# A change to a kernel

A Trainium2 kernel in raw Bass. Each change is traced through the code before it is run; then its result is given, and at the end why.

## The reference

~~~python
import numpy as np
import jax
import jax.numpy as jnp
def _softmax(x, axis=-1):
    return jax.nn.softmax(x, axis=axis)
def _gelu(x):
    return jax.nn.gelu(x, approximate=True)
def _silu(x):
    return jax.nn.silu(x)
def _sigmoid(x):
    return jax.nn.sigmoid(x)
def _layernorm(x, axis=-1, eps=1e-05):
    m = jnp.mean(x, axis=axis, keepdims=True)
    v = jnp.var(x, axis=axis, keepdims=True)
    return (x - m) / jnp.sqrt(v + eps)
def _scatter_add(tgt, idx, src, axis=0):
    return tgt.at[idx].add(src)
def _segment_sum(src, seg, n):
    return jax.ops.segment_sum(src, seg, n)
kernel_name = 'mk_adj_preln_d1_adj_r2_ef0f2d'
def setup_inputs(seed: int=0):
    np.random.seed(seed)
    _w = jnp.asarray
    def _rec_inputs():
        import jax
        import jax.numpy as jnp
        _gk = jax.random.key(seed)
        x = -0.0005207 + 1.001 * jax.random.normal(jax.random.fold_in(_gk, 1), (8192, 128), jnp.float32)
        _w = (1.0 + jnp.arange(8192, dtype=jnp.float32)) ** (-0.5)
        _w = _w / _w.mean()
        _pij = jnp.clip(0.000244141 * _w[:, None] * _w[None, :], 0.0, 1.0)
        _a = jax.random.uniform(jax.random.fold_in(_gk, 2), (8192, 8192)) < _pij
        _a = jnp.logical_or(_a, jnp.eye(8192, dtype=bool))
        _af = _a.astype(jnp.float32)
        _af = _af * jax.random.uniform(jax.random.fold_in(_gk, 3), (8192, 8192), jnp.float32, 0.05, 1)
        adj = _af
        return (x, adj)
    x, adj = _rec_inputs()
    def _L0_gnn_setup():
        import jax, jax.numpy as jnp
        import numpy as np
        ALPHA = 0.1
        N, F = (8192, 128)
        key = jax.random.key(seed)
        k1, k2, k3 = jax.random.split(key, 3)
        x = jax.random.normal(k1, (N, F), dtype=jnp.float32)
        adj = jax.random.uniform(k2, (N, N), dtype=jnp.float32)
        h = jax.random.normal(k3, (N, F), dtype=jnp.float32)
        return {'x': x, 'adj': adj, 'h': h}
    _L0_gnn_all = _L0_gnn_setup()
    _L0_gnn_in = {k: v for k, v in _L0_gnn_all.items() if k in ('h',)}
    del _L0_gnn_all
    return {'x': x, 'adj': adj, 'L0_gnn_h': _L0_gnn_in['h']}
def reference(x, adj, L0_gnn_h):
    import jax
    import jax.numpy as jnp
    def _L0_gnn_ref(x, adj, h):
        import jax, jax.numpy as jnp
        import numpy as np
        ALPHA = 0.1
        N, F = (8192, 128)
        return (1.0 - ALPHA) * (adj @ x) + ALPHA * h
    h = jnp.maximum(_layernorm(x, axis=-1), 0.0)
    x = x + _L0_gnn_ref(h, adj, L0_gnn_h)
    return x
_drawn_inputs = setup_inputs
def setup_inputs(seed=0):
    import zlib
    import numpy as np
    out = dict(_drawn_inputs(seed))
    spreads = {}
    factors = {}
    for name, (base, spread) in spreads.items():
        noise = np.random.default_rng([zlib.crc32(name.encode()), seed]).standard_normal(out[name].shape)
        drawn = base * np.exp(spread * noise) if base else spread * noise
        out[name] = jnp.asarray(drawn.astype(out[name].dtype))
    for name, factor in factors.items():
        out[name] = (out[name] * factor).astype(out[name].dtype)
    return out
~~~

## The kernel

This version passes the check below.

~~~python
from contextlib import ExitStack
import concourse.bass as bass
from concourse import mybir
F32 = mybir.dt.float32
F32R = mybir.dt.float32r
ALU = mybir.AluOpType
ACT = mybir.ActivationFunctionType
ALPHA = 0.1
EPS = 1e-05
P = 128
BM = 512
TILES_U = 4
TILES_G = 8
WIDE = 3
RING = 8
X_RING = 4
PLAIN = (0, 4, 8, 15, 25, 32, 36, 46, 50, 57)
PLAIN_AHEAD = (1, 1, 1, 0, 1, 0, 0, 1, 0, 1, 1, 0, 0, 1, 1, 0, 1, 0)
SPLIT = tuple(k for k in range(64) if k not in PLAIN)
CHUNKS = len(SPLIT) // WIDE
FIRST = 11
POOLED = (5, 8, 11, 14, 17)
EARLY_AT = (0, 6, 12, 20, 0, 6, 13, 20)
EARLY_FREE = (0, 0, 0, 0, 2, 6, 6, 8)
EARLY = 27
XADD = 1
SLOTS = 2
PARTS = 3
ROWS = 3
HALF = 4096.0
BELOW = 1.0 - 2.0 ** -13
def first_tile(c):
    return SPLIT[c * WIDE]
def plains_ahead(c):
    return range(sum(PLAIN_AHEAD[:c]), sum(PLAIN_AHEAD[:c + 1]))
def last_chunk(u):
    return max(min(c for c in range(CHUNKS) if first_tile(c) <= k < first_tile(c) + WIDE or
                   k in [PLAIN[p] for n in range(c + 1) for p in plains_ahead(n)])
               for k in range(u * TILES_U, (u + 1) * TILES_U))
def gnn_layer(nc, adj_t, x_t, h_t, out_t):
    GROUPS, F = x_t.shape[0], x_t.shape[1]
    BLOCKS, UNITS = adj_t.shape[0], adj_t.shape[1]
    KT = GROUPS * TILES_G
    BT = BM // P
    LAPS = UNITS // RING
    N_SPLIT = len(SPLIT)
    SPLIT_AT = [sum(k < g * TILES_G for k in SPLIT) for g in range(GROUPS + 1)]
    PLAIN_FIRST = first_tile(FIRST)
    assert F == P and UNITS * TILES_U == KT == len(PLAIN) + N_SPLIT and BLOCKS * BT == KT and UNITS % RING == 0
    assert TILES_G == 2 * TILES_U == 2 * BT and CHUNKS % SLOTS == CHUNKS % PARTS == 0
    assert SPLIT == tuple(k for c in range(CHUNKS) for k in range(first_tile(c), first_tile(c) + WIDE))
    assert all(first_tile(c) // (RING * TILES_U) == (first_tile(c) + WIDE - 1) // (RING * TILES_U)
               for c in range(CHUNKS)) and sum(PLAIN_AHEAD) == len(PLAIN)
    def chunk(i, c):
        return (i - 1) * CHUNKS + (CHUNKS - FIRST + c)
    def reused(i, c, slots=SLOTS):
        return not (isinstance(i, int) and i == 0 and c < FIRST + slots)
    def pooled(i, c):
        late = sum(n >= FIRST for n in POOLED)
        return (i - 1) * len(POOLED) + (late + sum(n < c for n in POOLED))
    def unit_landed(i, u):
        return i * (16 * LAPS) + 16 * (u // RING + 1)
    with ExitStack() as ctx:
        def sb(name, shape, dt=F32):
            return ctx.enter_context(nc.sbuf_tensor(name, shape, dt))
        def sem(name):
            return ctx.enter_context(nc.semaphore(name))
        room = sb("room", [P, X_RING * TILES_G // BT, BM])
        plain_h = sb("plain_h", [P, len(PLAIN), F])
        h1_sb = sb("h1_sb", [P, N_SPLIT, F], F32R)
        h2_sb = sb("h2_sb", [P, N_SPLIT, F], F32R)
        e_sb = sb("e_sb", [P, N_SPLIT, F], F32R)
        adj_sb = sb("adj_sb", [P, RING * TILES_U, BM])
        early_h = sb("early_h", [P, EARLY, F])
        a1_sb = sb("a1_sb", [P, PARTS, WIDE, BM], F32R)
        a2_sb = sb("a2_sb", [P, SLOTS, WIDE, BM], F32R)
        d_sb = sb("d_sb", [P, SLOTS, WIDE, BM], F32R)
        touch = sb("touch", [P, BT])
        identity = sb("identity", [P, P])
        stats = sb("stats", [P, TILES_G, 6])
        mean2 = sb("mean2", [P, TILES_G])
        shift = sb("shift", [P, 2, TILES_G])
        gap = sb("gap", [P, TILES_G])
        gap2 = sb("gap2", [P, TILES_G])
        spread = sb("spread", [P, TILES_G])
        within = sb("within", [P, TILES_G])
        var = sb("var", [P, TILES_G])
        std = sb("std", [P, TILES_G])
        rough = sb("rough", [P, TILES_G])
        square = sb("square", [P, TILES_G])
        error = sb("error", [P, TILES_G])
        rstd = sb("rstd", [P, 2, TILES_G])
        large = ctx.enter_context(nc.psum_tensor("large", [P, BM], F32))
        small = ctx.enter_context(nc.psum_tensor("small", [P, BM], F32))
        lead = ctx.enter_context(nc.psum_tensor("lead", [P, SLOTS * WIDE, BM], F32R))
        def rows(g, k):
            return lead[:, (g + 1) % ROWS * 2 + k // BT, k % BT * F:(k % BT + 1) * F].bitcast(F32)
        base_sb, xrow_sb, out_sb = room[:, 0, :], room[:, 1, :], room[:, 2, :]
        def x_tile(g, k):
            return room[:, g % X_RING * 2 + k // BT, k % BT * P:(k % BT + 1) * P]
        def unsplit(k):
            if k in PLAIN:
                return plain_h[:, PLAIN.index(k), :]
            g = k // TILES_G
            return early_h[:, EARLY_AT[g] + SPLIT.index(k) - SPLIT_AT[g], :]
        def group_of(part, g):
            return part[:, SPLIT_AT[g]:SPLIT_AT[g + 1], :]
        def unsplit_of(g):
            return early_h[:, EARLY_AT[g]:EARLY_AT[g] + SPLIT_AT[g + 1] - SPLIT_AT[g], :]
        def adj_of(c, t0=0, t1=None):
            at = first_tile(c) % (RING * TILES_U)
            return adj_sb[:, at + t0:at + (WIDE if t1 is None else t1), :]
        def lead_of(c, t0=0, t1=None):
            at = c % SLOTS * WIDE
            return lead[:, at + t0:at + (WIDE if t1 is None else t1), :]
        begin_loaded = sem("begin_loaded")
        x_loaded = [sem(f"x_loaded{g}") for g in range(GROUPS)]
        first_loaded = [sem(f"first_loaded{t}") for t in range(TILES_U - 1)]
        adj_loaded = [sem(f"adj_loaded{j}") for j in range(RING)]
        rows_ready = sem("rows_ready")
        cleared = sem("cleared")
        identity_ready = sem("identity_ready")
        base_loaded = sem("base_loaded")
        unit_used = sem("unit_used")
        ln_step = sem("ln_step")
        stats_ready = sem("stats_ready")
        var_ready = sem("var_ready")
        std_ready = sem("std_ready")
        rstd_ready = sem("rstd_ready")
        scale_ready = sem("scale_ready")
        h_ready = sem("h_ready")
        h1_ready = sem("h1_ready")
        h2_ready = sem("h2_ready")
        e_ready = sem("e_ready")
        h_split = sem("h_split")
        lead_ready = sem("lead_ready")
        a1_ready = sem("a1_ready")
        a1_pool = sem("a1_pool")
        a1_used = sem("a1_used")
        a2_dve = sem("a2_dve")
        a2_pool = sem("a2_pool")
        a2_used = sem("a2_used")
        d_ready = sem("d_ready")
        d_used = sem("d_used")
        base_summed = sem("base_summed")
        out_summed = sem("out_summed")
        large_taken = sem("large_taken")
        out_ready = sem("out_ready")
        stored = sem("stored")
        block = ctx.enter_context(nc.Block())
        @block.sync
        def _(sp):
            def load_x(g):
                if g >= X_RING:
                    sp.wait_ge(rows_ready, (g - X_RING + 1) * (TILES_G // BT))
                at = g % X_RING * 2
                sp.dma_start(room[:, at:at + 2, :], x_t[g]).then_inc(x_loaded[g], 16)
            def load_unit(i, u):
                at = u % RING * TILES_U
                if isinstance(i, int) and i == 0 and u == 0:
                    for t in range(TILES_U - 1):
                        sp.dma_start(adj_sb[:, t, :], adj_t[0, 0, :, t, :]).then_inc(first_loaded[t], 16)
                    sp.dma_start(adj_sb[:, TILES_U - 1, :],
                                 adj_t[0, 0, :, TILES_U - 1, :]).then_inc(adj_loaded[0], 16)
                    return
                sp.dma_start(adj_sb[:, at:at + TILES_U, :], adj_t[i, u]).then_inc(adj_loaded[u % RING], 16)
            def load_base(i, group, half):
                sp.dma_start(base_sb, h_t[i]).then_inc(base_loaded, 16)
                sp.dma_start(xrow_sb, x_t[group, :, half * BM:(half + 1) * BM]).then_inc(base_loaded, 16)
            def wait_for_room(i, u):
                j, v = (i, u - RING) if u >= RING else (i - 1, u + UNITS - RING)
                if isinstance(j, int) and j == 0 and (v + 1) * TILES_U <= PLAIN_FIRST:
                    sp.wait_ge(unit_used, v + 1)
                else:
                    sp.wait_ge(a2_used, chunk(j, last_chunk(v)) + 1)
            def store(i):
                sp.wait_ge(out_summed, i)
                sp.dma_start(out_t[i - 1], out_sb).then_inc(stored, 16)
            sp.dma_start(room[:, 0, :], x_t[0, :, 0:BM]).then_inc(begin_loaded, 16)
            sp.dma_start(room[:, 1, :], x_t[0, :, BM:2 * BM]).then_inc(x_loaded[0], 16)
            for u in range(UNITS):
                if u >= RING:
                    wait_for_room(0, u)
                load_unit(0, u)
                if u + 1 < GROUPS:
                    load_x(u + 1)
            sp.wait_ge(rows_ready, GROUPS * (TILES_G // BT))
            load_base(0, 0, 0)
            def load_block_unit(i, u, group, half):
                wait_for_room(i, u)
                load_unit(i, u)
                if u == RING + 4:
                    store(i)
                    load_base(i, group, half)
            for u in range(UNITS):
                load_block_unit(1, u, 0, 1)
            with sp.Fori(1, BLOCKS // 2) as pair:
                for u in range(UNITS):
                    load_block_unit(pair * 2, u, pair, 0)
                for u in range(UNITS):
                    load_block_unit(pair * 2 + 1, u, pair, 1)
            sp.wait_ge(out_ready, BLOCKS)
            sp.dma_start(out_t[BLOCKS - 1], out_sb).then_inc(stored, 16)
            sp.wait_ge(stored, 16 * (BLOCKS + 1))
        @block.gpsimd
        def _(pool):
            nc.gpsimd.memset(identity[:, :], 0.0).then_inc(cleared, 1)
            pool.wait_ge(cleared, 1)
            nc.gpsimd.affine_select(out=identity[:, :], in_=identity[:, :], compare_op=ALU.not_equal, fill=1.0,
                                    base=0, pattern=[[-1, P]], channel_multiplier=1).then_inc(identity_ready, 1)
            def scaled_cross_h(g):
                part = group_of(e_sb, g)
                pool.wait_ge(h2_ready, g + 1)
                nc.gpsimd.tensor_tensor(part, group_of(h2_sb, g).bitcast(F32), group_of(h1_sb, g).bitcast(F32),
                                        ALU.subtract).then_inc(e_ready, 1)
                pool.wait_ge(e_ready, g + 1)
                nc.gpsimd.tensor_scalar(part, part.bitcast(F32), HALF, 1.0, ALU.mult, ALU.mult).then_inc(h_split, 1)
            def landed(i, c):
                u0, u1 = first_tile(c) // TILES_U, (first_tile(c) + 1) // TILES_U
                pool.wait_ge(adj_loaded[u0 % RING], unit_landed(i, u0))
                if u1 > u0:
                    pool.wait_ge(adj_loaded[u1 % RING], unit_landed(i, u1))
            def leading_part(c):
                nc.gpsimd.tensor_scalar(a1_sb[:, c % PARTS, 0:2, :], adj_of(c, 0, 2), BELOW, 1.0,
                                        ALU.mult, ALU.mult).then_inc(a1_pool, 1)
            def trailing_parts(i, c):
                n, t0 = chunk(i, c), 2 if c in POOLED else 1
                if c + 1 in POOLED:
                    landed(i, c + 1)
                pool.wait_ge(a1_ready, n + 1)
                if reused(i, c):
                    pool.wait_ge(a2_used, n - SLOTS + 1)
                nc.gpsimd.tensor_tensor(a2_sb[:, c % SLOTS, t0:WIDE, :], adj_of(c, t0),
                                        a1_sb[:, c % PARTS, t0:WIDE, :].bitcast(F32),
                                        ALU.subtract).then_inc(a2_pool, 1)
                if c + 1 in POOLED:
                    leading_part(c + 1)
                if c == XADD and not (isinstance(i, int) and i == 0):
                    pool.wait_ge(base_loaded, i * 32)
                    pool.wait_ge(out_ready, i)
                    nc.gpsimd.tensor_tensor(out_sb, out_sb, xrow_sb, ALU.add).then_inc(out_summed, 1)
            for g in range(GROUPS):
                scaled_cross_h(g)
            if FIRST in POOLED:
                landed(0, FIRST)
                leading_part(FIRST)
            for c in range(FIRST, CHUNKS):
                trailing_parts(0, c)
            with pool.Fori(1, BLOCKS) as i:
                for c in range(CHUNKS):
                    trailing_parts(i, c)
        @block.tensor
        def _(pe):
            def turn(g):
                pe.wait_ge(begin_loaded if g == 0 else x_loaded[g], 16)
                if g >= ROWS:
                    pe.wait_ge(h_ready, (g - ROWS + 1) * TILES_G)
                for k in range(TILES_G):
                    if g == 0 and k == TILES_G // 2:
                        pe.wait_ge(x_loaded[0], 16)
                    mm = nc.tensor.transpose(rows(g, k), x_tile(g, k), identity[:, :])
                    if k % BT == BT - 1:
                        mm.then_inc(rows_ready, 1)
            def early_products(k0, k1):
                for k in range(k0, k1):
                    if k < TILES_U:
                        pe.wait_ge(first_loaded[k] if k < TILES_U - 1 else adj_loaded[0], 16)
                    pe.wait_ge(h_ready, k + 1)
                    mm = nc.tensor.matmul(large[:, :], unsplit(k), adj_sb[:, k % (RING * TILES_U), :],
                                          start=(k == 0), stop=False)
                    if k % TILES_U == TILES_U - 1:
                        mm.then_inc(unit_used, 1)
            def plain_product(i, p):
                k = PLAIN[p]
                pe.wait_ge(adj_loaded[k // TILES_U % RING], unit_landed(i, k // TILES_U))
                nc.tensor.matmul(large[:, :], plain_h[:, p, :], adj_sb[:, k % (RING * TILES_U), :],
                                 start=(p == 0), stop=False)
            def cross_products(i, c):
                pe.wait_ge(d_ready, chunk(i, c) + 1)
                for t in range(WIDE):
                    mm = nc.tensor.matmul(large[:, :], e_sb[:, c * WIDE + t, :], d_sb[:, c % SLOTS, t, :],
                                          start=False, stop=(c == CHUNKS - 1 and t == WIDE - 1))
                mm.then_inc(d_used, 1)
            def leading_products(i, c, first):
                pe.wait_ge(a1_ready, chunk(i, c) + 1)
                for t in reversed(range(WIDE)):
                    if t == 1 and c in POOLED:
                        pe.wait_ge(a1_pool, pooled(i, c) + 1)
                    mm = nc.tensor.matmul(small[:, :], h1_sb[:, c * WIDE + t, :], a1_sb[:, c % PARTS, t, :],
                                          start=(first and t == WIDE - 1), stop=False)
                mm.then_inc(a1_used, 1)
            def trailing_products(i, c):
                pe.wait_ge(a2_dve, chunk(i, c) + 1)
                pe.wait_ge(a2_pool, chunk(i, c) + 1)
                for t in range(WIDE):
                    mm = nc.tensor.matmul(small[:, :], h2_sb[:, c * WIDE + t, :], a2_sb[:, c % SLOTS, t, :],
                                          start=False, stop=(c == CHUNKS - 1 and t == WIDE - 1))
                mm.then_inc(a2_used, 1)
            def warm(count):
                for _ in range(count):
                    nc.tensor.matmul(small[:, 0:P], identity[:, :], identity[:, :], start=True, stop=True)
            pe.wait_ge(identity_ready, 1)
            warm(4)
            turn(0)
            warm(10)
            early_products(0, TILES_U // 2)
            turn(1)
            early_products(TILES_U // 2, TILES_U)
            turn(2)
            for u in range(1, (PLAIN_FIRST + TILES_U - 1) // TILES_U):
                pe.wait_ge(adj_loaded[u % RING], 16 * (u // RING + 1))
                early_products(u * TILES_U, min((u + 1) * TILES_U, PLAIN_FIRST))
                if u + 2 < GROUPS:
                    turn(u + 2)
            for c in range(FIRST, CHUNKS):
                g = (first_tile(c) + WIDE - 1) // TILES_G
                if c == FIRST or g != (first_tile(c - 1) + WIDE - 1) // TILES_G:
                    pe.wait_ge(h_split, g + 1)
                for p in plains_ahead(c):
                    if PLAIN[p] >= PLAIN_FIRST:
                        plain_product(0, p)
                cross_products(0, c)
                leading_products(0, c, c == FIRST)
                trailing_products(0, c)
            with pe.Fori(1, BLOCKS) as i:
                for c in range(CHUNKS):
                    if c == 0:
                        pe.wait_ge(large_taken, i)
                    for p in plains_ahead(c):
                        plain_product(i, p)
                    cross_products(i, c)
                    if c == 0:
                        pe.wait_ge(out_ready, i)
                    leading_products(i, c, c == 0)
                    trailing_products(i, c)
        @block.scalar
        def _(act):
            act.dma_start(touch[:, :], adj_t[0, 0, :, 0, 0:BT]).then_inc(stored, 16)
            def deviation(n, k0=0, k1=TILES_G):
                act.wait_ge(var_ready, n + 1)
                nc.scalar.activation(std[:, k0:k1], var[:, k0:k1], ACT.Sqrt,
                                     scale=(1.0 - ALPHA) ** -2).then_inc(std_ready, 1)
            def normalise(g, k0, k1):
                for k in range(k0, k1):
                    nc.scalar.activation(unsplit(g * TILES_G + k), rows(g, k), ACT.Relu,
                                         scale=rstd[:, g % 2, k:k + 1],
                                         bias=shift[:, g % 2, k:k + 1]).then_inc(h_ready, 1)
            def leading_h(g):
                act.wait_ge(h_ready, g * TILES_G + TILES_G)
                nc.scalar.activation(group_of(h1_sb, g), unsplit_of(g), ACT.Copy,
                                     scale=BELOW / HALF).then_inc(h1_ready, 1)
            deviation(0, 0, BT)
            act.wait_ge(scale_ready, 1)
            normalise(0, 0, BT)
            deviation(1, BT, TILES_G)
            act.wait_ge(scale_ready, 2)
            normalise(0, BT, TILES_G)
            deviation(2)
            leading_h(0)
            for g in range(1, GROUPS):
                if EARLY_FREE[g]:
                    act.wait_ge(unit_used, EARLY_FREE[g])
                act.wait_ge(scale_ready, g + 2)
                normalise(g, 0, TILES_G - 2)
                if g < GROUPS - 1:
                    deviation(g + 2)
                normalise(g, TILES_G - 2, TILES_G)
                leading_h(g)
            def leading_part(i, c):
                n = chunk(i, c)
                u0, u1 = first_tile(c) // TILES_U, (first_tile(c) + WIDE - 1) // TILES_U
                act.wait_ge(adj_loaded[u0 % RING], unit_landed(i, u0))
                if u1 > u0:
                    act.wait_ge(adj_loaded[u1 % RING], unit_landed(i, u1))
                if reused(i, c):
                    act.wait_ge(a2_dve, n - SLOTS + 1)
                nc.scalar.activation(lead_of(c), adj_of(c), ACT.Copy, scale=BELOW).then_inc(lead_ready, 1)
                if reused(i, c, PARTS):
                    act.wait_ge(a1_used, n - PARTS + 1)
                    act.wait_ge(a2_pool, n - PARTS + 1)
                t0 = 2 if c in POOLED else 0
                nc.scalar.activation(a1_sb[:, c % PARTS, t0:WIDE, :], adj_of(c, t0), ACT.Copy,
                                     scale=BELOW).then_inc(a1_ready, 1)
            for c in range(FIRST, CHUNKS):
                if c == FIRST:
                    act.wait_ge(h_ready, KT)
                leading_part(0, c)
            with act.Fori(1, BLOCKS) as i:
                for c in range(CHUNKS):
                    leading_part(i, c)
        @block.vector
        def _(dve):
            STEPS = 5
            def statistics(g, k):
                if k % BT == 0:
                    dve.wait_ge(rows_ready, g * (TILES_G // BT) + (k // BT + 1))
                done = nc.vector.bn_stats(stats[:, k, :], rows(g, k))
                if k == TILES_G - 1 or (g == 0 and k == BT - 1):
                    done.then_inc(stats_ready, 1)
            def sums(n, k0=0, k1=TILES_G):
                s = stats[:, k0:k1, :]
                dve.wait_ge(stats_ready, n + 1)
                nc.vector.tensor_tensor(gap[:, k0:k1], s[:, :, 1], s[:, :, 4], ALU.subtract)
                nc.vector.tensor_tensor(spread[:, k0:k1], s[:, :, 2], s[:, :, 5], ALU.add)
                nc.vector.tensor_tensor(mean2[:, k0:k1], s[:, :, 1], s[:, :, 4], ALU.add).then_inc(ln_step, 1)
            def variance(n, k0=0, k1=TILES_G):
                dve.wait_ge(ln_step, n * STEPS + 1)
                nc.vector.tensor_scalar(within[:, k0:k1], spread[:, k0:k1], 1.0 / F, EPS, ALU.mult, ALU.add)
                nc.vector.scalar_tensor_tensor(gap2[:, k0:k1], gap[:, k0:k1], 0.25, gap[:, k0:k1],
                                               ALU.mult, ALU.mult).then_inc(ln_step, 1)
                dve.wait_ge(ln_step, n * STEPS + 2)
                nc.vector.tensor_tensor(var[:, k0:k1], within[:, k0:k1], gap2[:, k0:k1],
                                        ALU.add).then_inc(var_ready, 1)
            def inverse(g, n, k0=0, k1=TILES_G):
                ahead = 1 <= g < GROUPS - 1
                dve.wait_ge(std_ready, n + 1)
                nc.vector.reciprocal(rough[:, k0:k1], std[:, k0:k1]).then_inc(ln_step, 1)
                if ahead:
                    for k in range(BT):
                        statistics(g + 1, k)
                dve.wait_ge(ln_step, n * STEPS + 3)
                nc.vector.tensor_tensor(square[:, k0:k1], rough[:, k0:k1], rough[:, k0:k1],
                                        ALU.mult).then_inc(ln_step, 1)
                if ahead:
                    statistics(g + 1, BT)
                dve.wait_ge(ln_step, n * STEPS + 4)
                nc.vector.scalar_tensor_tensor(error[:, k0:k1], square[:, k0:k1], -0.5 * (1.0 - ALPHA) ** -2, var[:, k0:k1],
                                               ALU.mult, ALU.mult).then_inc(ln_step, 1)
                if ahead:
                    statistics(g + 1, BT + 1)
                dve.wait_ge(ln_step, n * STEPS + 5)
                if g >= 2:
                    dve.wait_ge(h_ready, (g - 1) * TILES_G)
                nc.vector.scalar_tensor_tensor(rstd[:, g % 2, k0:k1], error[:, k0:k1], 1.5, rough[:, k0:k1],
                                               ALU.add, ALU.mult).then_inc(rstd_ready, 1)
                if ahead:
                    statistics(g + 1, BT + 2)
                dve.wait_ge(rstd_ready, n + 1)
                nc.vector.scalar_tensor_tensor(shift[:, g % 2, k0:k1], mean2[:, k0:k1], -0.5,
                                               rstd[:, g % 2, k0:k1], ALU.mult, ALU.mult).then_inc(scale_ready, 1)
                if ahead:
                    statistics(g + 1, BT + 3)
            def trailing_h(g):
                dve.wait_ge(h1_ready, g + 1)
                nc.vector.scalar_tensor_tensor(group_of(h2_sb, g), group_of(h1_sb, g).bitcast(F32), -HALF,
                                               unsplit_of(g), ALU.mult, ALU.add).then_inc(h2_ready, 1)
            def add_large(i):
                dve.wait_ge(base_loaded, i * 32)
                dve.wait_ge(d_used, chunk(i, 0))
                nc.vector.scalar_tensor_tensor(base_sb, base_sb, ALPHA, large[:, :],
                                               ALU.mult, ALU.add).then_inc(large_taken, 1)
            def add_small(i):
                dve.wait_ge(large_taken, i)
                dve.wait_ge(a2_used, chunk(i, 0))
                dve.wait_ge(stored, i * 16)
                nc.vector.scalar_tensor_tensor(out_sb, small[:, :], HALF + 1.0, base_sb,
                                               ALU.mult, ALU.add).then_inc(out_ready, 1)
            def add_last():
                dve.wait_ge(base_loaded, BLOCKS * 32)
                nc.vector.scalar_tensor_tensor(base_sb, base_sb, ALPHA, xrow_sb,
                                               ALU.mult, ALU.add).then_inc(base_summed, 1)
                dve.wait_ge(base_summed, 1)
                dve.wait_ge(d_used, chunk(BLOCKS, 0))
                nc.vector.tensor_tensor(base_sb, large[:, :], base_sb, ALU.add).then_inc(large_taken, 1)
            def trailing_parts(i, c, between=None):
                n = chunk(i, c)
                dve.wait_ge(lead_ready, n + 1)
                if reused(i, c):
                    dve.wait_ge(d_used, n - SLOTS + 1)
                nc.vector.scalar_tensor_tensor(d_sb[:, c % SLOTS, 0:WIDE, :], lead_of(c).bitcast(F32),
                                               1.0 + 1.0 / HALF, adj_of(c),
                                               ALU.mult, ALU.subtract).then_inc(d_ready, 1)
                if between is not None:
                    between(i)
                if reused(i, c):
                    dve.wait_ge(a2_used, n - SLOTS + 1)
                t1 = 2 if c in POOLED else 1
                nc.vector.tensor_tensor(a2_sb[:, c % SLOTS, 0:t1, :], adj_of(c, 0, t1),
                                        lead_of(c, 0, t1).bitcast(F32), ALU.subtract).then_inc(a2_dve, 1)
            for k in range(BT):
                statistics(0, k)
            sums(0, 0, BT)
            variance(0, 0, BT)
            statistics(0, BT)
            inverse(0, 0, 0, BT)
            for k in range(BT + 1, TILES_G):
                statistics(0, k)
            sums(1, BT, TILES_G)
            variance(1, BT, TILES_G)
            inverse(0, 1, BT, TILES_G)
            for k in range(TILES_G):
                statistics(1, k)
            sums(2)
            variance(2)
            for g in range(1, GROUPS):
                inverse(g, g + 1)
                if g < GROUPS - 1:
                    sums(g + 2)
                trailing_h(g - 1)
                if g < GROUPS - 1:
                    variance(g + 2)
            trailing_h(GROUPS - 1)
            for c in range(FIRST, CHUNKS):
                trailing_parts(0, c)
            with dve.Fori(1, BLOCKS) as i:
                for c in range(CHUNKS):
                    trailing_parts(i, c, add_large if c == 0 else None)
                    if c == 0:
                        add_small(i)
            add_last()
            add_small(BLOCKS)
def kernel(x, adj, L0_gnn_h):
    import numpy as np
    import concourse.bacc as bacc
    from concourse.bass_utils import run_bass_kernel_spmd
    x, adj, h = (np.asarray(a) for a in (x, adj, L0_gnn_h))
    N, F = x.shape
    blocks, units = N // BM, N // (P * TILES_U)
    def transposed(a, rows):
        return np.ascontiguousarray(a.reshape(-1, rows, F).transpose(0, 2, 1))
    arrays = {
        "adj_t": np.ascontiguousarray(adj.reshape(blocks, BM, units, TILES_U, P).transpose(0, 2, 4, 3, 1)),
        "x_t": transposed(x, TILES_G * P),
        "h_t": transposed(h, BM),
    }
    nc = bacc.Bacc("TRN2", target_bir_lowering=False, num_devices=1,
                   dynamic_dma_scratch_size=1024)
    args = [nc.dram_tensor(name, a.shape, F32, kind="ExternalInput").ap() for name, a in arrays.items()]
    out = nc.dram_tensor("out_t", (blocks, F, BM), F32, kind="ExternalOutput").ap()
    gnn_layer(nc, *args, out)
    r = run_bass_kernel_spmd(nc, [arrays], core_ids=[0])
    return np.ascontiguousarray(r.results[0]["out_t"].transpose(0, 2, 1).reshape(N, F))
~~~

## The check

Each version is built for the chip and then run in the instruction-level simulator with its race detector on. The run must end, and the outputs must be finite and agree with the reference within bounds. A version can fail by a data race, a semaphore race, a deadlock, NaN or inf, wrong values, a read of memory that it has not written, or a refusal by the build. The simulator fills memory that was never written with NaN and refuses most reads of bytes that still belong to an earlier tile.

## Change 1, to the kernel above

~~~diff
--- before.py
+++ after.py
@@ -78,20 +78,18 @@
         touch = sb("touch", [P, BT])
         identity = sb("identity", [P, P])
         stats = sb("stats", [P, TILES_G, 6])
-        mean2 = sb("mean2", [P, TILES_G])
         shift = sb("shift", [P, 2, TILES_G])
         gap = sb("gap", [P, TILES_G])
         gap2 = sb("gap2", [P, TILES_G])
         spread = sb("spread", [P, TILES_G])
-        within = sb("within", [P, TILES_G])
         var = sb("var", [P, TILES_G])
         std = sb("std", [P, TILES_G])
-        rough = sb("rough", [P, TILES_G])
-        square = sb("square", [P, TILES_G])
+        lever = sb("lever", [P, TILES_G])
         error = sb("error", [P, TILES_G])
         rstd = sb("rstd", [P, 2, TILES_G])
         large = ctx.enter_context(nc.psum_tensor("large", [P, BM], F32))
         small = ctx.enter_context(nc.psum_tensor("small", [P, BM], F32))
+        mean2, within, rough = [small[:, 3 * P + n * TILES_G:3 * P + (n + 1) * TILES_G] for n in range(3)]
         lead = ctx.enter_context(nc.psum_tensor("lead", [P, SLOTS * WIDE, BM], F32R))
         def rows(g, k):
             return lead[:, (g + 1) % ROWS * 2 + k // BT, k % BT * F:(k % BT + 1) * F].bitcast(F32)
@@ -132,6 +130,7 @@
         h1_ready = sem("h1_ready")
         h2_ready = sem("h2_ready")
         e_ready = sem("e_ready")
+        e_last = sem("e_last")
         h_split = sem("h_split")
         lead_ready = sem("lead_ready")
         a1_ready = sem("a1_ready")
@@ -210,10 +209,13 @@
                                     base=0, pattern=[[-1, P]], channel_multiplier=1).then_inc(identity_ready, 1)
             def scaled_cross_h(g):
                 part = group_of(e_sb, g)
-                pool.wait_ge(h2_ready, g + 1)
-                nc.gpsimd.tensor_tensor(part, group_of(h2_sb, g).bitcast(F32), group_of(h1_sb, g).bitcast(F32),
-                                        ALU.subtract).then_inc(e_ready, 1)
-                pool.wait_ge(e_ready, g + 1)
+                if g < GROUPS - 1:
+                    pool.wait_ge(h2_ready, g + 1)
+                    nc.gpsimd.tensor_tensor(part, group_of(h2_sb, g).bitcast(F32), group_of(h1_sb, g).bitcast(F32),
+                                            ALU.subtract).then_inc(e_ready, 1)
+                    pool.wait_ge(e_ready, g + 1)
+                else:
+                    pool.wait_ge(e_last, 1)
                 nc.gpsimd.tensor_scalar(part, part.bitcast(F32), HALF, 1.0, ALU.mult, ALU.mult).then_inc(h_split, 1)
             def landed(i, c):
                 u0, u1 = first_tile(c) // TILES_U, (first_tile(c) + 1) // TILES_U
@@ -239,11 +241,11 @@
                     pool.wait_ge(base_loaded, i * 32)
                     pool.wait_ge(out_ready, i)
                     nc.gpsimd.tensor_tensor(out_sb, out_sb, xrow_sb, ALU.add).then_inc(out_summed, 1)
-            for g in range(GROUPS):
+            landed(0, FIRST)
+            for g in range(GROUPS - 1):
                 scaled_cross_h(g)
-            if FIRST in POOLED:
-                landed(0, FIRST)
-                leading_part(FIRST)
+            leading_part(FIRST)
+            scaled_cross_h(GROUPS - 1)
             for c in range(FIRST, CHUNKS):
                 trailing_parts(0, c)
             with pool.Fori(1, BLOCKS) as i:
@@ -298,7 +300,7 @@
                 mm.then_inc(a2_used, 1)
             def warm(count):
                 for _ in range(count):
-                    nc.tensor.matmul(small[:, 0:P], identity[:, :], identity[:, :], start=True, stop=True)
+                    nc.tensor.matmul(large[:, 0:P], identity[:, :], identity[:, :], start=True, stop=True)
             pe.wait_ge(identity_ready, 1)
             warm(4)
             turn(0)
@@ -408,6 +410,7 @@
                 nc.vector.tensor_scalar(within[:, k0:k1], spread[:, k0:k1], 1.0 / F, EPS, ALU.mult, ALU.add)
                 nc.vector.scalar_tensor_tensor(gap2[:, k0:k1], gap[:, k0:k1], 0.25, gap[:, k0:k1],
                                                ALU.mult, ALU.mult).then_inc(ln_step, 1)
+            def variance_sum(n, k0=0, k1=TILES_G):
                 dve.wait_ge(ln_step, n * STEPS + 2)
                 nc.vector.tensor_tensor(var[:, k0:k1], within[:, k0:k1], gap2[:, k0:k1],
                                         ALU.add).then_inc(var_ready, 1)
@@ -419,12 +422,12 @@
                     for k in range(BT):
                         statistics(g + 1, k)
                 dve.wait_ge(ln_step, n * STEPS + 3)
-                nc.vector.tensor_tensor(square[:, k0:k1], rough[:, k0:k1], rough[:, k0:k1],
+                nc.vector.tensor_tensor(lever[:, k0:k1], rough[:, k0:k1], var[:, k0:k1],
                                         ALU.mult).then_inc(ln_step, 1)
                 if ahead:
                     statistics(g + 1, BT)
                 dve.wait_ge(ln_step, n * STEPS + 4)
-                nc.vector.scalar_tensor_tensor(error[:, k0:k1], square[:, k0:k1], -0.5 * (1.0 - ALPHA) ** -2, var[:, k0:k1],
+                nc.vector.scalar_tensor_tensor(error[:, k0:k1], lever[:, k0:k1], -0.5 * (1.0 - ALPHA) ** -2, rough[:, k0:k1],
                                                ALU.mult, ALU.mult).then_inc(ln_step, 1)
                 if ahead:
                     statistics(g + 1, BT + 1)
@@ -444,6 +447,10 @@
                 dve.wait_ge(h1_ready, g + 1)
                 nc.vector.scalar_tensor_tensor(group_of(h2_sb, g), group_of(h1_sb, g).bitcast(F32), -HALF,
                                                unsplit_of(g), ALU.mult, ALU.add).then_inc(h2_ready, 1)
+            def cross_h():
+                g = GROUPS - 1
+                nc.vector.scalar_tensor_tensor(group_of(e_sb, g), group_of(h1_sb, g).bitcast(F32), -(HALF + 1.0),
+                                               unsplit_of(g), ALU.mult, ALU.add).then_inc(e_last, 1)
             def add_large(i):
                 dve.wait_ge(base_loaded, i * 32)
                 dve.wait_ge(d_used, chunk(i, 0))
@@ -481,25 +488,30 @@
                 statistics(0, k)
             sums(0, 0, BT)
             variance(0, 0, BT)
+            variance_sum(0, 0, BT)
             statistics(0, BT)
             inverse(0, 0, 0, BT)
             for k in range(BT + 1, TILES_G):
                 statistics(0, k)
             sums(1, BT, TILES_G)
             variance(1, BT, TILES_G)
+            variance_sum(1, BT, TILES_G)
             inverse(0, 1, BT, TILES_G)
             for k in range(TILES_G):
                 statistics(1, k)
             sums(2)
             variance(2)
+            variance_sum(2)
             for g in range(1, GROUPS):
                 inverse(g, g + 1)
                 if g < GROUPS - 1:
                     sums(g + 2)
+                    variance(g + 2)
                 trailing_h(g - 1)
                 if g < GROUPS - 1:
-                    variance(g + 2)
+                    variance_sum(g + 2)
             trailing_h(GROUPS - 1)
+            cross_h()
             for c in range(FIRST, CHUNKS):
                 trailing_parts(0, c)
             with dve.Fori(1, BLOCKS) as i:
~~~

### Trace

1. The hunks, in order.
 - Hunk 1 drops the SBUF tensors `mean2`, `within`, `rough` and `square`, adds `lever`, and makes the first three columns 384..407 of PSUM tensor `small`.
 - Hunk 2 adds semaphore `e_last`.
 - Hunk 3 makes the pool's last group wait on `e_last` and skip the subtract.
 - Hunk 4 moves `landed(0, FIRST)` to the front of the pool queue, and `leading_part(FIRST)` before the last `scaled_cross_h`.
 - Hunk 5 moves `warm` from `small` to `large`.
 - Hunks 6 and 7 split `variance_sum` off `variance` and replace `square` by `lever`.
 - Hunk 8 adds `cross_h`, which writes `e_sb` group 7 from DVE.
 - Hunk 9 places the new calls.

2. Operand legality of the new PSUM views. The Trainium skill's PSUM page allows a VectorE instruction at most one PSUM tensor input; a second reads as zeros. Going through them:
 - `mean2` is written from two SBUF `stats` views.
 - `within` is written from SBUF `spread`.
 - `var` reads `within` (PSUM) and `gap2` (SBUF).
 - `rough` is written from `std` (SBUF).
 - `lever` reads `rough` (PSUM) and `var` (SBUF).
 - `error` reads `lever` (SBUF) and `rough` (PSUM).
 - `rstd` reads `error` (SBUF) and `rough` (PSUM).
 - `shift` reads `mean2` (PSUM) and `rstd` (SBUF).

 The old form `square = rough * rough` would have had two PSUM inputs; it is gone. All writes are fp32, and the columns end at 408 of 512. Slicing a view again is already done by `s = stats[...]` followed by `s[:, :, 1]`. No operand breaks a rule.

3. Does another engine touch bank `small` while DVE uses it? ACT reads `var` and writes `std`, both still SBUF, and its scale and bias are `rstd` and `shift`, also SBUF. GpSimd uses none of the three names. PE's `warm` now writes `large`. The first PE write to `small` is `leading_products(0, 11, True)`, after `pe.wait_ge(a1_ready, chunk(0, 11) + 1)`, where chunk(0, 11) = -C + C - 11 + 11 = 0, so a1_ready >= 1. ACT increments that after `act.wait_ge(h_ready, KT)`, 64. The 64th h_ready comes from `normalise(7, ...)`, behind `scale_ready` >= 9, which the `shift` instruction of `inverse(7, 8)` increments. That is the last read of `mean2`, and every read of `rough` and `within` precedes it in DVE order. The chain closes the collision and the overwrite.

4. Do stale bits or LN leftovers spoil `small`? The first matmul there is t = 2 with `start=(first and t == WIDE - 1)`, M = 128, N = 512. It clears the whole bank over all quadrants and overwrites every column, so columns 384..407 hold nothing old.

5. Does `warm` harm `large`? warm(4), turn(0) and warm(10) all precede `early_products(0, 2)`, whose k = 0 matmul has `start=(k == 0)` and writes all 512 columns. TensorE matmuls complete in program order, and DVE first reads `large` in `add_large`. The warm output is overwritten unread.

6. ln_step counts. Per n: sums gives +1, variance's `gap2` +2, reciprocal +3, `lever` +4, `error` +5. First trip, n = 0: variance waits 1, variance_sum waits 2, `lever` waits 3, `error` waits 4, `rstd` waits 5. Middle, g = 3: inverse(3, 4) leaves 25; sums(5) makes 26, variance(5) waits 26 and makes 27, trailing_h(2) adds none, variance_sum(5) waits 27. Last, g = 7: inverse(7, 8) waits 43..45, after variance(8) left 42. Each wait matches its producer, and `lever` read by `error` sits behind +4.

7. Does the split open a hazard on `within`, `gap2` or `var`? variance(g+2) writes `within` and `gap2` before trailing_h(g-1). Their previous reader, variance_sum(g+1), was issued an iteration earlier on DVE, and inverse(g, g+1) has since waited for `std_ready`, which ACT gives only after that sum's `var_ready`. `trailing_h` touches neither buffer. `var` is rewritten by variance_sum(g+2), after `lever` of inverse(g, g+1) and after ACT's deviation read, covered by the std_ready wait. The increment of `gap2` stands in for `within`, issued just before it on the strict FIFO queue, with ln_step waited on. `var_ready` still follows trailing_h(g-1), so ACT's `deviation(g + 2)` waits on nothing new; trailing_h(g-1) needs only `leading_h(g - 1)`, earlier on ACT. No cycle.

8. Partial columns. sums(0, 0, 4) through inverse(0, 0, 0, 4) touch columns 0..3; the n = 1 pass touches 4..7; from n = 2 all eight are written before being read. No unwritten PSUM word is read.

9. Is the value of `cross_h` right? Before: h2 = h - 4096·h1, e = 4096·(h2 - h1) = 4096·(h - 4097·h1). The new line computes h - 4097·h1 (`-(HALF + 1.0)`) and the pool still multiplies by HALF. The only change is that the rounding of h2 to F32R no longer enters e, of the order of e's own rounding. The rearranged `error` is rough·var·rough with the same constant. Algebra holds.

10. Ordering around `cross_h`. It reads h1 group 7, covered by `dve.wait_ge(h1_ready, g + 1)` = 8 in trailing_h(7) just before, and `unsplit_of(7)`, early_h rows from 20, complete since leading_h(7) read them after h_ready 64; no later group reuses them. The pool reads `part` after `e_last` >= 1. The removed `h2_ready` >= 8 wait also ordered PE's h2 reads through h_split. PE still waits `h_split` 8, behind e_last, behind trailing_h(7) on DVE's FIFO; `a2_dve` in `trailing_products` also comes from DVE instructions after it. e_ready now stops at 7 and only the pool waits on it, up to g + 1 = 7.

11. Pool reorder: deadlock? SPLIT[33] = 40, so chunk 11 is tiles 40..42, unit 10, slot 2; `unit_landed(0, 10)` = 32. Loading unit 10 needs `unit_used` >= 3, from PE early products through tile 11, needing h_ready 12. That path uses SP, PE, ACT and DVE; the pool's only contribution is `identity_ready`, given earlier. x loads wait on rows_ready, likewise free of the pool. The up-front wait ends.

12. `leading_part(11)` writes `a1_sb[:, 2, 0:2]`, its first use, reading landed tiles. PE waits a1_pool >= pooled(0, 11) + 1 = 1, where pooled is -5 + (3 + 2) = 0. Slot 2 of adj is refilled by (1, 2), after a2_used for unit 10's last chunk; that depends on `a2_pool`, issued later on the pool. It waits on nothing from group 7, so scaled_cross_h(7) follows. h_split still counts 1..8 in order, and PE needs 6 at chunk 11.

13. Weighing. No fault remains; SBUF use shrinks by three 32-byte tiles. The riskiest access is DVE scratch in bank `small` against PE's first write there, closed by `act.wait_ge(h_ready, KT)` ahead of a1_ready. The forecast is that the version passes.

Verdict before the run: it passes the check (chance of passing: 93 in 100).

### Result

The version passed the check. It also gave the right result on a Trainium2 chip.

## Why change 1 passed

A near version failed with a data race:

~~~text
PsumBankConflict: PSUM bank conflict (core 0): DVE WRITE(small) and the earlier PE WRITE(small) both use PSUM bank 1, partitions 0-31, and nothing orders them: the earlier instruction is PE instruction #22 and engine DVE is only synchronized with PE instructions through #8.
Prior Instruction I-654 :  PE Matmult out=[dt.float32@small_set:[[512, 128], [1, 128]]] in=[dt.float32@identity_set:[[128, 128], [1, 128]], dt.float32@identity_set:[[128, 128], [1, 128]]] start_tensor_calc=True stop_tensor_calc=True tile_size=(128, 128) tile_position=(0, 0) 
[cut]
~~~

From that version to this one:

~~~diff
--- before.py
+++ after.py
@@ -301,5 +301,5 @@
             def warm(count):
                 for _ in range(count):
-                    nc.tensor.matmul(small[:, 0:P], identity[:, :], identity[:, :], start=True, stop=True)
+                    nc.tensor.matmul(large[:, 0:P], identity[:, :], identity[:, :], start=True, stop=True)
             pe.wait_ge(identity_ready, 1)
             warm(4)
~~~

The likeliest break was DVE scratch sharing a PSUM bank with TensorE. `mean2`, `within` and `rough` now lie in columns 384..407 of `small`. The line that keeps this safe early is `nc.tensor.matmul(large[:, 0:P], ...)` in `warm`. In the near version that line still wrote `small[:, 0:P]`.

The message names that pair of engines: a DVE write of `small` against a PE Matmult on `identity` with start and stop both true, which is a `warm` matmul. Its columns 0..127 do not meet 384..407. The rule, from the message and the PSUM page, is that two engines must be ordered per bank, not per address.

The counts fit the code. Four `warm` matmuls and four transposes make #8, where `rows_ready` first rises; that is the wait DVE has passed. Adding the other four transposes and `warm(10)` gives #22, the last of those ten. The DVE write is likely `mean2` in `sums(0, 0, BT)`; the message does not print it.

After the change, PE first writes `small` in `leading_products(0, 11, True)`. That sits behind `a1_ready`, `act.wait_ge(h_ready, KT)` and the ninth `scale_ready`, hence after the last scratch read. The `warm` output in `large` is overwritten by the `k == 0` start matmul.

The trace in hindsight. The forecast was right. Step 3 decided it: it saw that `warm` now writes `large`, and followed PE's first write of `small` back to the ninth `scale_ready`. Step 5 closed the other side, the `warm` output left in `large`.

Recounts agree: `chunk(0, 11)` is 0, `pooled(0, 11)` is -5 + 5 = 0, SPLIT[33] is 40, `unit_landed(0, 10)` is 32, and the `ln_step` waits of `inverse(7, 8)` are 43 to 45. The result, in the simulator and on the chip, agrees with step 11 that there is no deadlock, with step 9 that the values hold, and with step 2 that no operand reads wrongly; no instruction here has two PSUM inputs, so that rule itself was not tried.

To carry over. When scratch moves into a spare part of a PSUM tensor, list every other engine's access to that whole bank, warm-up matmuls included, and find the semaphore chain that orders each against the scratch; disjoint columns do not help.
